# Modulated transformer block: causal attention, then a grouped mixture of experts

A Trainium2 kernel in raw Bass, and a series of changes to it. Each change is traced through the code, then its result is given.

The kernel runs 16 batches through five instruction streams in one block; `every_batch` peels the first and the last batch and loops over the rest. During the attention and the tail of batch `b` the engines also work through the expert units of batch `m = b - 1`: 16 experts times two halves of the sequence make 32 units, of which 20 are spread over the head pairs and 12 run in the tail. The tensor engine fills the PSUM banks, the scalar engine does the exponentials, the tanh and the rounding copies, the vector engine does row maxima and products, and the gpsimd engine forms the low part of `act` and adds the expert output to the stream. `act` and `a_part` have two slots indexed by `u % 2`. Within the batches, ordering between engines comes from semaphores whose target is `b * per + k`, so each such count grows over the batches and is never reset.

## The inputs

The reference program's inputs, by name, type and shape:

~~~text
L0_attn_x: float32 [16, 512, 256]
L0_attn_w_qkv: float32 [256, 768]
L0_attn_w_proj: float32 [256, 256]
L0_attn_b_proj: float32 [256]
L0_ffn_router_weight: float32 [16, 256]
L0_ffn_router_bias: float32 [16]
L0_ffn_w_gate: float32 [16, 128, 256]
L0_ffn_w_up: float32 [16, 128, 256]
L0_ffn_w_down: float32 [16, 256, 128]
L0_c: float32 [16, 256]
L0_wmod: float32 [256, 1536]
~~~

## The kernel

This version passes the check below. Parts that the changes do not touch are left out, as marked.

~~~python
from contextlib import ExitStack
import numpy as np
import concourse.bass as bass
from concourse import mybir
ALU = mybir.AluOpType
ACT = mybir.ActivationFunctionType
F32 = mybir.dt.float32
F32R = mybir.dt.float32r
BF16 = mybir.dt.bfloat16
AX_X = mybir.AxisListType.X
P = 128
BATCH, SEQ, DIM = 16, 512, 256
HEADS, HD = 16, 16
EXPERTS, INNER = 16, 128
GROUPS, TOP_GROUPS, TOP_K = 4, 2, 4
ROUTED_SCALE = 2.5
EPS = 1e-5
TILES = SEQ // P
KC = DIM // P
PAIRS = HEADS // 2
STRIP = 64
MROW = 48
OG = 4
SCALE = HD ** -0.5
NEG = -1e9
S_FILLS = 7
T_FILLS = 3
KT_AT = {0: 0, 1: SEQ, 3: SEQ + 3 * P, 2: 2 * SEQ}
PROBS = 2 * SEQ + 2 * P
ROUTER_STEPS = 36
EXPERT_W = 2 * KC * INNER + DIM
PRODUCTS = ((0, 0), (0, 1), (1, 0))
HALF = SEQ // 2
UNITS = 2 * EXPERTS
IN_TAIL = 12
class Signal:
    def __init__(self, sem, per):
        self.sem, self.per = sem, per
    def at(self, b, k):
        return b * self.per + k
def wait(eng, signal, b, k):
    value = signal.at(b, k)
    if isinstance(value, int) and value <= 0:
        return
    eng.wait_ge(signal.sem, value)
def wait_apart(eng, signal, b, k, passed):
    wait(eng, signal, b, k)
    eng.sem_inc(passed.sem, 1)
def build(nc, x, wqkv, wproj, bproj, rw, rbias, wex, ct, wmod, cosq, sinq, tril_bias, ident, pick, out):
    with ExitStack() as ctx:
        def sb(name, shape, dt=F32):
            return ctx.enter_context(nc.sbuf_tensor(name, shape, dt))
        def ps(name, shape):
            return ctx.enter_context(nc.psum_tensor(name, shape, F32))
        def signal(name, per):
            return Signal(ctx.enter_context(nc.semaphore(name)), per)
# ... lines 57 to 75 left out
        QT = sb("QT", [P, PAIRS, SEQ], F32R)
        KT = sb("KT", [P, PAIRS, SEQ], F32R)
        V = sb("V", [P, TILES, HEADS, HD + 1])
        probs = sb("probs", [P, 2, PROBS])
        OT = sb("OT", [P, HEADS // OG, SEQ])
# ... lines 81 to 100 left out
        QS, KS = stacks[:, 0], stacks[:, 1]
# ... lines 102 to 105 left out
        R = work[:, :, :].rearrange("p s n -> p (s n)").rearrange("p (i n) -> p i n", i=16)
        w_mod = [flat[:, 0:6 * DIM], OT[:, :, :].rearrange("p g n -> p (g n)")[:, 0:6 * DIM]]
        c_sb, c_e, c_d, c_r, c_s = (flat[:, 6 * DIM + i * 32:6 * DIM + i * 32 + 32] for i in range(5))
        gfin = flat[0:BATCH, 6 * DIM + 160:9 * DIM + 160].rearrange("p (t n) -> p t n", t=3)
        g16, sg16 = work[0:BATCH, 0, :], work[0:BATCH, 1, :]
        b16 = o_tok[0:BATCH, 0, :]
        stage = [t[:, :, :].rearrange("p t d -> p (t d)")[:, 0:EXPERT_W] for t in (x1, x1_prev)]
        ps_s = ps("ps_s", [P, 2, SEQ])
        ps_t = ps("ps_t", [P, 2, SEQ])
        ps_o = ps("ps_o", [P, SEQ])
        ps_g = ps("ps_g", [P, SEQ])
        ps_y = ps("ps_y", [P, SEQ])
        ps_c = ps("ps_c", [P, SEQ])
        gate_dram = nc.dram_tensor("gate_dram", (BATCH, 3, DIM), F32).ap()
        weights_in = signal("weights_in", 0)
        consts_in = signal("consts_in", 0)
        mod_in = signal("mod_in", 0)
        expert_in = [signal(f"expert_in{i}", 0) for i in range(2)]
        w_high_done = signal("w_high_done", 0)
        w_low_done = signal("w_low_done", 0)
        setup_v = signal("setup_v", 0)
        o_cleared = signal("o_cleared", 0)
        setup_p = signal("setup_p", 0)
        setup_a = signal("setup_a", 0)
        setup_t = signal("setup_t", 0)
        gates_out = signal("gates_out", 0)
        x_loaded = signal("x_loaded", 16)
        xres_loaded = signal("xres_loaded", 16)
        prev_copied = signal("prev_copied", 16)
        gates_loaded = signal("gates_loaded", 32)
        gateb_loaded = signal("gateb_loaded", 16)
# ... lines 137 to 140 left out
        pv_done = signal("pv_done", HEADS)
        g_done, u_done, c_done = (signal(n, UNITS) for n in ("g_done", "u_done", "c_done"))
        d_done = signal("d_done", UNITS)
        h1_tr = signal("h1_tr", KC)
        o_tr = signal("o_tr", TILES)
# ... lines 146 to 153 left out
        ot_ready = signal("ot_ready", HEADS // OG)
        tanh_done = signal("tanh_done", UNITS)
        a_high_done = signal("a_high_done", UNITS)
        a_low_done = signal("a_low_done", UNITS)
        h2_high = signal("h2_high", KC)
        h2_low = signal("h2_low", KC)
        h1_ready = signal("h1_ready", KC)
        rounded = signal("rounded", 2 * TILES)
        v_ready = signal("v_ready", TILES)
        on_ready = signal("on_ready", 2)
        stack_ready = signal("stack_ready", 4 * TILES)
        h2_ready = signal("h2_ready", KC)
        rexp_done = signal("rexp_done", 1)
        ct_ready = signal("ct_ready", 1)
        s_used = signal("s_used", PAIRS * S_FILLS)
        m_high = signal("m_high", PAIRS)
        m_ready = signal("m_ready", PAIRS)
        gt_done, gu_done, a_ready = (signal(n, UNITS) for n in ("gt_done", "gu_done", "a_ready"))
        ln1 = signal("ln1", 4)
        ln2 = signal("ln2", 4)
        mod_a = signal("mod_a", 1)
        mod_b = signal("mod_b", 1)
        linv = signal("linv", TILES)
        o_tok_ready = signal("o_tok_ready", TILES)
        roped = signal("roped", TILES)
        low_ready = signal("low_ready", TILES)
        ga_mul = signal("ga_mul", 2)
# ... lines 181 to 191 left out
        LAST = BATCH - 1
        def every_batch(eng, first, middle, last):
            first(0)
            with eng.Fori(1, LAST) as b:
                middle(b)
            last(LAST)
        block = ctx.enter_context(nc.Block())
        def after_pair(p):
            first = (5 * p + 1) // 2
            return list(range(first, (5 * p + 6) // 2))
        assert [u for p in range(PAIRS) for u in after_pair(p)] == list(range(UNITS - IN_TAIL))
        @block.sync
        def _(sp):
            def dram_x(b):
                return x[b].rearrange("(t p) d -> p t d", p=P)
            def gate_rows(b, lo, hi):
                src = gate_dram[b, lo:hi, :]
                return bass.AP(src.tensor, src.offset, [[0, P], [DIM, hi - lo], [1, DIM]]) if isinstance(b, int) \
                    else gate_dram[bass.ds(b, 1), lo:hi, :].broadcast_to([P, hi - lo, DIM])
            sp.dma_start(x_in[:], dram_x(0)).then_inc(x_loaded.sem, 16)
            sp.dma_start(c_sb, ct).then_inc(mod_in.sem, 16)
            for c in range(KC):
                sp.dma_start(w_mod[c], wmod[:, c, :]).then_inc(mod_in.sem, 16)
            sp.dma_start(b16, bproj.broadcast_to([BATCH, DIM])).then_inc(mod_in.sem, 16)
            sp.dma_start(idn[:], ident).then_inc(consts_in.sem, 16)
            sp.dma_start(cos_t[:], cosq).then_inc(consts_in.sem, 16)
            sp.dma_start(sin_t[:], sinq).then_inc(consts_in.sem, 16)
            sp.dma_start(mask[:], tril_bias).then_inc(consts_in.sem, 16)
            sp.dma_start(pick_f[:], pick).then_inc(consts_in.sem, 16)
            sp.dma_start(rb[:], rbias.broadcast_to([P, EXPERTS])).then_inc(consts_in.sem, 16)
            sp.dma_start(w_qkv[:], wqkv).then_inc(weights_in.sem, 16)
            sp.dma_start(w_proj[:], wproj).then_inc(weights_in.sem, 16)
# ... lines 224 to 233 left out
            def set_aside(b):
                wait(sp, x1_ready, b, 2)
                wait(sp, ln2, b, 4)
                wait(sp, stored, b - 1, 32)
                sp.dma_start(x1_prev[:], x1[:]).then_inc(prev_copied.sem, 16)
                wait(sp, y_ready, b - 1, 2)
                sp.dma_start(gate_b[:], gate_rows(b, 1, 2).rearrange("p o d -> p (o d)")).then_inc(gateb_loaded.sem, 16)
            def store(b):
                dst = out[b].rearrange("(t p) d -> p t d", p=P)
                for f in range(2):
                    wait(sp, out_ready, b, f + 1)
                    sp.dma_start(dst[:, 2 * f:2 * f + 2, :], x1_prev[:, 2 * f:2 * f + 2, :]).then_inc(stored.sem, 16)
# ... lines 246 to 262 left out
            store(LAST)
            sp.wait_ge(stored.sem, 32 * BATCH)
        @block.tensor
        def _(pe):
            mm = nc.tensor.matmul
            def fill_s(b, p, k):
                f = p * S_FILLS + k
                wait(pe, s_used, b, f - 1)
                bank = ps_s[:, f % 2, :]
                if k == S_FILLS - 1:
                    wait(pe, m_ready, b, p + 1)
                    for t in range(TILES):
                        ins = nc.tensor.transpose(bank[:, t * P:(t + 1) * P], mt[:, t, :], idn[:])
                else:
                    r0 = STRIP * (k // 3)
                    for qt, at, n in (((3, 0, SEQ),), ((2, 0, 3 * P),), ((0, 0, 2 * P), (1, 2 * P, 2 * P)))[k % 3]:
                        ins = mm(bank[:, at:at + n], QT[r0:r0 + MROW, p, qt * P:(qt + 1) * P],
                                 KT[r0:r0 + MROW, p, 0:n], start=True, stop=True)
                ins.then_inc(s_filled.sem, 1)
            def fill_t(b, h, k):
                f = h * T_FILLS + k
                if k == 0 and h % 2 == 0:
                    wait(pe, s_used, b, (h // 2 + 1) * S_FILLS)
                wait(pe, exp_done, b, f - 1)
                if f < 2:
                    wait(pe, ct_ready, b - 1, 1)
                bank = ps_t[:, f % 2, :]
                r0, p = STRIP * (h % 2), h // 2
                for kt, at, q0 in (((0, 0, 0),), ((3, 2 * P, 2 * P), (1, 0, P)), ((2, 0, 2 * P),))[k]:
                    ins = mm(bank[:, at:at + SEQ - q0], KT[r0:r0 + STRIP, p, kt * P:(kt + 1) * P],
                             QT[r0:r0 + STRIP, p, q0:SEQ], start=True, stop=True)
                ins.then_inc(t_filled.sem, 1)
            def values(b, h):
# ... lines 296 to 302 left out
                for kt in range(TILES):
                    n = SEQ - kt * P
                    ins = mm(ps_o[r0:r0 + HD + 1, kt * P:SEQ], V[:, kt, h, :], probs[:, h % 2, KT_AT[kt]:KT_AT[kt] + n],
                             start=kt == 0, stop=kt == TILES - 1)
                ins.then_inc(pv_done.sem, 1)
            def gate_or_up(b, u, which):
                e, t0 = u % EXPERTS, HALF * (u // EXPERTS)
                n = 0
                for c in range(KC):
                    w0 = (KC * which + c) * INNER
                    for a, x_ in PRODUCTS:
                        n += 1
                        ins = mm(ps_g[:, which * HALF:(which + 1) * HALF], w_part[a][:, e, w0:w0 + INNER],
                                 h2_part[x_][:, c, t0:t0 + HALF], start=n == 1, stop=n == KC * len(PRODUCTS))
                ins.then_inc((g_done, u_done)[which].sem, 1)
            def gate(b, u):
                if u == 0:
                    wait(pe, h2_low, b, KC)
                wait(pe, gu_done, b, u)
                gate_or_up(b, u, 0)
            def up(b, u):
                wait(pe, tanh_done, b, u + 1)
                wait(pe, gt_done, b, u + 1)
                gate_or_up(b, u, 1)
            def weight(b, u):
                if u == 0:
                    wait(pe, ct_ready, b, 1)
                wait(pe, a_ready, b, u)
                t0 = HALF * (u // EXPERTS)
                mm(ps_c[:, 0:HALF], pick_r[:, u % EXPERTS:u % EXPERTS + 1].broadcast_to([2 * EXPERTS, P]),
                   cT[:, t0:t0 + HALF], start=True, stop=True).then_inc(c_done.sem, 1)
            def down(b, u):
                e = u % EXPERTS
                wait(pe, a_low_done, b, u + 1)
                if e == 0:
                    if u:
                        wait(pe, y_ready, b, 1)
                    else:
                        wait(pe, y_ready, b - 1, 2)
                for t in range(2):
                    for n, (a, w) in enumerate(PRODUCTS):
                        ins = mm(ps_y[:, t * DIM:(t + 1) * DIM], a_part[a][:, u % 2, t * P:(t + 1) * P],
                                 w_part[w][:, e, 2 * KC * INNER:EXPERT_W], start=e == 0 and t == 0 and n == 0,
                                 stop=e == EXPERTS - 1 and n == len(PRODUCTS) - 1, skip_group_check=True)
                ins.then_inc(d_done.sem, 1)
            def unit(b, u):
                gate(b, u)
                up(b, u)
                weight(b, u)
                if u:
                    down(b, u - 1)
            def attention(b, moe):
                m = b - 1
                wait(pe, stack_ready, b, 4 * TILES)
                for k in range(S_FILLS):
                    fill_s(b, 0, k)
                for p in range(PAIRS):
                    h0, h1, more = 2 * p, 2 * p + 1, p + 1 < PAIRS
                    u = after_pair(p)
                    if more:
                        fill_s(b, p + 1, 0)
                    fill_t(b, h0, 0)
                    if moe:
                        gate(m, u[0])
                    if more:
                        fill_s(b, p + 1, 1)
                    fill_t(b, h0, 1)
                    if moe:
                        up(m, u[0])
                    if more:
                        fill_s(b, p + 1, 2)
                    fill_t(b, h0, 2)
                    if more:
                        fill_s(b, p + 1, 3)
                    if moe:
                        weight(m, u[0])
                        if u[0]:
                            down(m, u[0] - 1)
                    if more:
                        fill_s(b, p + 1, 4)
                    if p:
                        values(b, h0 - 1)
                    if more:
                        fill_s(b, p + 1, 5)
                    fill_t(b, h1, 0)
                    if moe:
                        gate(m, u[1])
                    fill_t(b, h1, 1)
                    if moe:
                        up(m, u[1])
                    fill_t(b, h1, 2)
                    if moe:
                        weight(m, u[1])
                        down(m, u[1] - 1)
                    if more:
                        fill_s(b, p + 1, 6)
                    values(b, h0)
                    if moe:
                        for v in u[2:]:
                            unit(m, v)
                values(b, HEADS - 1)
            def h1_transposes(b):
                wait(pe, ln1, b, 4)
                for c in range(KC):
                    bank = ps_s[:, c, :]
                    for t in range(TILES):
                        ins = nc.tensor.transpose(bank[:, t * P:(t + 1) * P], x_in[:, t, c * P:(c + 1) * P], idn[:])
                    ins.then_inc(h1_tr.sem, 1)
# ... lines 411 to 437 left out
            def o_transposes(b, t):
                if t == 0:
                    wait(pe, ot_ready, b, HEADS // OG)
                if t:
                    wait(pe, o_tok_ready, b, t)
                for g in range(HEADS // OG):
                    ins = nc.tensor.transpose(ps_o[:, g * P:(g + 1) * P], OT[:, g, t * P:(t + 1) * P], idn[:])
                ins.then_inc(o_tr.sem, 1)
            def on_transposes(b, f):
                wait(pe, o_tok_ready, b, TILES)
# ... lines 448 to 476 left out
            def weight_transposes(b):
                wait(pe, router, b, ROUTER_STEPS)
                for t in range(TILES):
                    ins = nc.tensor.transpose(ps_o[0:2 * EXPERTS, t * P:(t + 1) * P], cs[:, t, :], idn[:])
                ins.then_inc(c_tr.sem, 1)
            def tail(b, moe, more):
                n, m = b + 1, b - 1
                def units(*us):
                    if moe:
                        for u in us:
                            unit(m, UNITS - IN_TAIL + u)
# ... lines 488 to 522 left out
                if moe:
                    down(m, UNITS - 1)
                h2_transposes(b, 0)
                if more:
                    stack(n, 3)
                h2_transposes(b, 1)
                logits(b)
                weight_transposes(b)
            pe.wait_ge(mod_in.sem, 64)
            pe.wait_ge(setup_v.sem, 3)
            scT = c_s.rearrange("p (c b) -> p c b", c=KC)
            for i, (a, col) in enumerate([(1, 0), (1, 1), (0, 0), (0, 1), (4, 0), (4, 1), (3, 0), (3, 1)]):
                for c in range(KC):
                    ins = mm(ps_c[:, i * BATCH:(i + 1) * BATCH], w_mod[c][:, a * DIM + col * P:a * DIM + (col + 1) * P],
                             scT[:, c, :], start=c == 0, stop=c == KC - 1)
            ins.then_inc(setup_t.sem, 1)
            pe.wait_ge(o_cleared.sem, 1)
            for i, a in enumerate((2, 5)):
                for c in range(KC):
                    ins = mm(ps_o[0:BATCH, i * DIM:(i + 1) * DIM], scT[:, c, :], w_mod[c][:, a * DIM:(a + 1) * DIM],
                             start=c == 0, stop=c == KC - 1)
            ins.then_inc(setup_t.sem, 1)
            pe.wait_ge(consts_in.sem, 96)
            pe.wait_ge(weights_in.sem, 48)
            h1_transposes(0)
            for t in range(TILES):
# ... lines 549 to 551 left out
            def batch(b, moe, more):
                attention(b, moe)
                tail(b, moe, more)
            every_batch(pe, lambda b: batch(b, False, True), lambda b: batch(b, True, True),
                        lambda b: batch(b, True, False))
            for u in range(UNITS):
# ... lines 558 to 560 left out
        def _(ac):
            def copy(dst, src):
                return nc.scalar.activation(dst, src, ACT.Copy)
            def exps(b, h, k):
                f = h * T_FILLS + k
                wait(ac, t_filled, b, f + 1)
                if k == 0:
                    wait(ac, pv_done, b, h - 1)
                at, n = ((0, SEQ), (SEQ, SEQ), (2 * SEQ, 2 * P))[k]
                nc.scalar.activation(probs[:, h % 2, at:at + n], ps_t[:, f % 2, 0:n], ACT.Exp, scale=SCALE)\
                    .then_inc(exp_done.sem, 1)
            def high(b, u):
                wait(ac, a_ready, b, u + 1)
                if u >= 2:
                    wait(ac, d_done, b, u - 1)
                else:
                    wait(ac, d_done, b - 1, UNITS)
                copy(a_part[0][:, u % 2, :], act[:, u % 2, :]).then_inc(a_high_done.sem, 1)
            def tanh(b, u):
                wait(ac, g_done, b, u + 1)
                if u >= 2:
                    wait(ac, a_low_done, b, u - 1)
                else:
                    wait(ac, a_low_done, b - 1, UNITS)
                nc.scalar.activation(act[:, u % 2, :], ps_g[:, 0:HALF], ACT.Tanh, scale=0.5).then_inc(tanh_done.sem, 1)
            def unit(b, u):
                if u:
                    high(b, u - 1)
                tanh(b, u)
            def o_out(b, g):
                wait(ac, pv_done, b, OG * (g + 1))
                wait(ac, stack_tr, b, 4 * TILES)
                copy(OT[:, g, :], ps_o[:]).then_inc(ot_ready.sem, 1)
            def attention(b, moe):
                m = b - 1
                for p in range(PAIRS):
                    u = after_pair(p)
                    exps(b, 2 * p, 0)
                    if moe:
                        unit(m, u[0])
                    exps(b, 2 * p, 1)
                    exps(b, 2 * p, 2)
                    if p and (2 * p - 1) % OG == OG - 1:
                        o_out(b, (2 * p - 1) // OG)
                    exps(b, 2 * p + 1, 0)
                    if moe:
                        unit(m, u[1])
                    exps(b, 2 * p + 1, 1)
                    exps(b, 2 * p + 1, 2)
                    if moe:
                        for v in u[2:]:
                            unit(m, v)
                o_out(b, HEADS // OG - 1)
# ... lines 614 to 620 left out
            def v_out(b, t):
                wait(ac, qkv_done, b, t + 1)
                wait(ac, pv_done, b - 1, HEADS)
                copy(V[:, t, :, 0:HD], ps_s[:, 1, (t % 2) * DIM:(t % 2 + 1) * DIM].rearrange("p (h d) -> p h d", d=HD))\
                    .then_inc(v_ready.sem, 1)
            def round_qk(b, t):
                wait(ac, rope_sum, b, t + 1)
                wait(ac, stack_tr, b, 4 * t)
                if t == 0:
                    wait(ac, o_tr, b - 1, TILES)
                src = work[:, 0, :].rearrange("p (s h d) -> p s h d", s=2, d=HD)
                for i, (dst, step) in enumerate(((QS, 2), (KS, 1))):
                    view = dst[:, :, 0:MROW].rearrange("p h (s d) -> p s h d", d=HD)[:, 0:step + 1:step]
                    nc.scalar.activation(view.bitcast(F32R), src[:, i:i + 1].broadcast_to([P, 2, HEADS, HD]), ACT.Copy)\
                        .then_inc(rounded.sem, 1)
            def stack_out(b, t):
                for k in range(4):
                    f = 4 * t + k
                    wait(ac, stack_tr, b, f + 1)
                    if t == 0 and k == 0:
                        wait(ac, t_filled, b - 1, HEADS * T_FILLS)
                    dst = (QT, KT)[k // 2][:, 4 * (k % 2):4 * (k % 2) + 4, t * P:(t + 1) * P]
                    copy(dst, ps_t[:, f % 2, :].rearrange("p (j n) -> p j n", j=4)).then_inc(stack_ready.sem, 1)
            def on_out(b, f):
                wait(ac, on_tr, b, f + 1)
                src = ps_o[:].rearrange("p (t c n) -> p c t n", t=2, c=KC)
                dst = onT[:, :, 2 * f * P:(2 * f + 2) * P].rearrange("p c (t n) -> p c t n", t=2)
                copy(dst, src).then_inc(on_ready.sem, 1)
            def h2_out(b, c):
                if c == 0:
                    wait(ac, mod_b, b, 1)
                    if not (isinstance(b, int) and b == LAST):
                        wait(ac, qkv_done, b + 1, TILES)
                    wait(ac, u_done, b - 1, UNITS)
                wait(ac, h2_tr, b, c + 1)
                nc.scalar.activation(h2T[:, c, :], ps_o[:], ACT.Identity,
                                     scale=modB[:, c:c + 1], bias=modB[:, 2 + c:3 + c]).then_inc(h2_ready.sem, 1)
                wait(ac, h2_ready, b, c + 1)
                copy(h2_part[0][:, c, :], h2T[:, c, :]).then_inc(h2_high.sem, 1)
            def tail(b, moe, more):
                n, m = b + 1, b - 1
                def units(*us):
                    if moe:
                        for u in us:
                            unit(m, UNITS - IN_TAIL + u)
                if more:
                    h1_out(n)
                units(0)
                if more:
                    v_out(n, 0)
                units(1, 2)
                if more:
                    round_qk(n, 0)
                on_out(b, 0)
                if more:
                    stack_out(n, 0)
                units(3)
                if more:
                    v_out(n, 1)
                    round_qk(n, 1)
                units(4)
                on_out(b, 1)
# ... lines 683 to 685 left out
                if more:
                    v_out(n, 2)
                    round_qk(n, 2)
                units(6, 7)
                if more:
                    stack_out(n, 2)
                units(8, 9)
                if more:
                    v_out(n, 3)
                    round_qk(n, 3)
                units(10, 11)
                if moe:
                    high(m, UNITS - 1)
                h2_out(b, 0)
                if more:
                    stack_out(n, 3)
                h2_out(b, 1)
                wait(ac, logits_done, b, 1)
                nc.scalar.activation(R[:, 0, :], ps_o[:, 0:TILES * EXPERTS], ACT.Exp, scale=-1.0)\
                    .then_inc(rexp_done.sem, 1)
                wait(ac, c_tr, b, 1)
                wait(ac, c_done, b - 1, UNITS)
                copy(cT[:], ps_o[0:2 * EXPERTS, :]).then_inc(ct_ready.sem, 1)
            ac.wait_ge(mod_in.sem, 64)
            nc.scalar.activation(c_e, c_sb, ACT.Exp, scale=-1.0).then_inc(setup_a.sem, 1)
            ac.wait_ge(setup_p.sem, 5)
            ac.wait_ge(gates_out.sem, 16)
            h1_out(0)
            for t in range(TILES):
                v_out(0, t)
                round_qk(0, t)
                stack_out(0, t)
            for e in range(EXPERTS):
                ac.wait_ge(expert_in[e % 2].sem, 16 * (e // 2 + 1))
                copy(w_part[0][:, e, :], stage[e % 2]).then_inc(w_high_done.sem, 1)
            def batch(b, moe, more):
                attention(b, moe)
                tail(b, moe, more)
# ... lines 724 to 729 left out
        def _(ve):
# ... lines 731 to 741 left out
            def maxima(b, p):
                wait(ve, s_used, b, p * S_FILLS + 6)
                wait(ve, s_filled, b, p * S_FILLS)
                src = mmax[:, 2 * p:2 * p + 2, :]
                dst = mt[:, :, :].rearrange("p t (h r) -> p h t r", h=2)
                high, low = dst[:, :, :, MROW:MROW + 1], dst[:, :, :, MROW + 1:MROW + 2]
                src = src.unsqueeze(3)
                ts(high.bitcast(F32R), src, -1.0, None, ALU.mult).then_inc(m_high.sem, 1)
                wait(ve, m_high, b, p + 1)
                stt(out=low.bitcast(F32R).rearrange("p h t o -> p h (t o)"), in0=src.rearrange("p h t o -> p h (t o)"),
                    scalar=-1.0, in1=high.rearrange("p h t o -> p h (t o)"), op0=ALU.mult, op1=ALU.subtract)\
                    .then_inc(m_ready.sem, 1)
            def maxima_in(b, p):
                f = p * S_FILLS + S_FILLS - 1
                wait(ve, s_filled, b, f + 1)
                tt(QT[:, p, :], ps_s[:, f % 2, :], QT[:, p, :].bitcast(F32), ALU.add).then_inc(s_used.sem, 1)
            def gate_tanh(b, u):
                wait(ve, tanh_done, b, u + 1)
                buf = act[:, u % 2, :]
                stt(out=buf, in0=buf, scalar=1.0, in1=ps_g[:, 0:HALF], op0=ALU.add, op1=ALU.mult)\
                    .then_inc(gt_done.sem, 1)
            def gate_up(b, u):
                wait(ve, u_done, b, u + 1)
                wait(ve, gt_done, b, u + 1)
                buf = act[:, u % 2, :]
                tt(buf, buf, ps_g[:, HALF:SEQ], ALU.mult).then_inc(gu_done.sem, 1)
            def weigh(b, u):
                wait(ve, c_done, b, u + 1)
                wait(ve, gu_done, b, u + 1)
                buf = act[:, u % 2, :]
                tt(buf, buf, ps_c[:, 0:HALF], ALU.mult).then_inc(a_ready.sem, 1)
                if u % EXPERTS == 0 and u:
                    scaled(b, 0)
            def unit(b, u):
                gate_tanh(b, u)
                gate_up(b, u)
                weigh(b, u)
            def scaled(b, f):
                wait(ve, d_done, b, EXPERTS * (f + 1))
                if f == 0:
                    wait(ve, gateb_loaded, b, 16)
                    wait(ve, out_ready, b - 1, 2)
                else:
                    wait(ve, out_ready, b, 1)
                tt(y_sb[:, :].rearrange("p (t d) -> p t d", t=2), ps_y[:].rearrange("p (t d) -> p t d", t=2),
                   gate_b[:, :].unsqueeze(1).broadcast_to([P, 2, DIM]), ALU.mult).then_inc(y_ready.sem, 1)
            def norm(b, src, dst, sig, rs, first):
                if first:
                    for t in range(TILES):
                        ins = nc.vector.bn_stats(stats[:, t, :], src[:, t, :])
                    ins.then_inc(sig.sem, 1)
                    wait_apart(ve, sig, b, 1, ve_passed)
# ... lines 794 to 803 left out
            def norm1(b, first):
                if first:
                    wait(ve, x_loaded, b, 16)
                    wait(ve, rstd2, b - 2, 1)
                norm(b, x_in, x_in, ln1, rstd1, first)
            def attention(b, moe, more):
                m = b - 1
                def reds(*ks):
                    if p + 1 < PAIRS:
                        for k in ks:
                            row_max(b, p + 1, k)
                for k in range(S_FILLS - 1):
                    row_max(b, 0, k)
                maxima(b, 0)
                maxima_in(b, 0)
                for p in range(PAIRS):
                    u = after_pair(p)
                    reds(0, 1)
                    if moe:
                        gate_tanh(m, u[0])
                    reds(2, 3)
                    if moe:
                        gate_up(m, u[0])
                    reds(4)
                    if moe:
                        weigh(m, u[0])
                    reds(5)
                    if p + 1 < PAIRS:
                        maxima(b, p + 1)
                    if moe:
                        gate_tanh(m, u[1])
                        gate_up(m, u[1])
                        weigh(m, u[1])
                    if p + 1 < PAIRS:
                        maxima_in(b, p + 1)
                    if moe:
                        for v in u[2:]:
                            unit(m, v)
                    if more and p == 2:
                        norm1(b + 1, True)
                    if more and p == 4:
                        norm1(b + 1, False)
                    if more and p == 5:
                        wait(ve, h1_ready, b, KC)
                        nc.vector.tensor_copy(modA[:], mods_of(b + 1, 0)).then_inc(mod_a.sem, 1)
                    if p == 5:
                        wait(ve, h2_ready, b - 1, KC)
                        nc.vector.tensor_copy(modB[:], mods_of(b, 4)).then_inc(mod_b.sem, 1)
            def mods_of(b, lo):
                if isinstance(b, int):
                    return mods[:, b, lo:lo + 4]
                return mods[:, bass.ds(b, 1), lo:lo + 4].rearrange("p o n -> p (o n)")
            def o_token(b, t):
                wait(ve, o_tr, b, t + 1)
                wait(ve, on_tr, b - 1, 2)
                src = ps_o[:].rearrange("p (h r) -> p h r", r=32)
                nc.vector.reciprocal(lin[:, t % 2, :].unsqueeze(2), src[:, :, HD:HD + 1]).then_inc(linv.sem, 1)
                wait(ve, linv, b, t + 1)
                tt(o_tok[:, t, :].rearrange("p (h d) -> p h d", d=HD), src[:, :, 0:HD],
                   lin[:, t % 2, :].unsqueeze(2).broadcast_to([P, HEADS, HD]), ALU.mult).then_inc(o_tok_ready.sem, 1)
            def rope(b, t):
                wait(ve, qkv_done, b, t + 1)
# ... lines 866 to 871 left out
                tt(work[:, 0, :].rearrange("p (g d) -> p g d", d=HD // 2),
                   ps_s[:, 0, :].rearrange("p (g d) -> p g d", d=HD // 2),
                   cos_t[:, t:t + 1, :].broadcast_to([P, 4 * HEADS, HD // 2]), ALU.mult)
                tt(c, src[:, :, ::-1, :], sin_t[:, t:t + 1, :, :].broadcast_to(full), ALU.mult).then_inc(roped.sem, 1)
            def low_qk(b, t):
                wait(ve, rounded, b, 2 * t + 2)
                src = work[:, 0, :].rearrange("p (s h d) -> p s h d", s=2, d=HD)
                tt(QS[:, :, HD:2 * HD].bitcast(F32R), src[:, 0], QS[:, :, 0:HD], ALU.subtract)
                tt(KS[:, :, 2 * HD:3 * HD].bitcast(F32R), src[:, 1], KS[:, :, 0:HD], ALU.subtract)\
                    .then_inc(low_ready.sem, 1)
            def residual(b, f):
# ... lines 883 to 886 left out
                t1 = y_sb[:, :].rearrange("p (t d) -> p t d", t=2)
                tt(view, view, gates[:, 1:2, :].broadcast_to([P, 2, DIM]), ALU.add).then_inc(xg_add.sem, 1)
                wait(ve, proj_done, b, f + 1)
                wait(ve, x1_ready, b, f)
                wait(ve, out_ready, b - 1, 1)
                tt(t1, ps_o[:].rearrange("p (t d) -> p t d", t=2), gates[:, 0:1, :].broadcast_to([P, 2, DIM]),
                   ALU.mult).then_inc(ga_mul.sem, 1)
                wait(ve, ga_mul, b, f + 1)
                wait(ve, xg_add, b, f + 1)
                tt(view, view, t1, ALU.add).then_inc(x1_ready.sem, 1)
            def h2_rest(b, c):
                wait(ve, h2_high, b, c + 1)
                tt(h2_part[1][:, c, :], h2T[:, c, :], h2_part[0][:, c, :].bitcast(F32), ALU.subtract)\
                    .then_inc(h2_low.sem, 1)
            def route(b):
                k = [0]
                def step(ins, then=wait):
                    k[0] += 1
                    ins.then_inc(router.sem, 1)
                    then(ve, router, b, k[0])
                G = GROUPS
# ... lines 908 to 970 left out
                def units(*us):
                    if moe:
                        for u in us:
                            unit(m, UNITS - IN_TAIL + u)
# ... lines 975 to 1005 left out
                    rope(n, 3)
                units(10, 11)
                if moe:
                    scaled(m, 1)
                if more:
                    low_qk(n, 3)
                h2_rest(b, 0)
                h2_rest(b, 1)
                route(b)
            nc.vector.memset(ps_o[:], 0.0).then_inc(o_cleared.sem, 1)
            ve.wait_ge(setup_a.sem, 1)
            ts(c_d, c_e, 1.0, None, ALU.add).then_inc(setup_v.sem, 1)
            ve.wait_ge(setup_v.sem, 1)
            nc.vector.reciprocal(c_r, c_d).then_inc(setup_v.sem, 1)
            ve.wait_ge(setup_v.sem, 2)
            tt(c_s, c_r, c_sb, ALU.mult).then_inc(setup_v.sem, 1)
            ve.wait_ge(setup_t.sem, 1)
            src = ps_c[:, 0:8 * BATCH].rearrange("p (i b) -> p b i", i=8)
            for i, add in enumerate((1.0, 0.0, 1.0, 0.0)):
                ins = ts(mods[:, :, 2 * i:2 * i + 2], src[:, :, 2 * i:2 * i + 2], add, None, ALU.add)
            ins.then_inc(setup_v.sem, 1)
            ve.wait_ge(setup_t.sem, 2)
            ts(g16, ps_o[0:BATCH, :], 0.0, 2.0, ALU.is_ge, ALU.mult).then_inc(setup_v.sem, 1)
            ve.wait_ge(setup_v.sem, 5)
            ts(g16, g16, -1.0, None, ALU.add).then_inc(setup_v.sem, 1)
            ts(sg16, ps_o[0:BATCH, :], -1.0, None, ALU.mult).then_inc(setup_v.sem, 1)
            ve.wait_ge(setup_v.sem, 7)
            stt(out=sg16, in0=sg16, scalar=0.25, in1=ps_o[0:BATCH, :], op0=ALU.max, op1=ALU.max).then_inc(setup_v.sem, 1)
            ve.wait_ge(setup_v.sem, 8)
            tt(gfin[:, 0:2, :].rearrange("p t n -> p (t n)"), g16, sg16, ALU.mult).then_inc(setup_v.sem, 1)
            ve.wait_ge(setup_v.sem, 9)
            tt(gfin[:, 2, :], gfin[:, 0, :], b16, ALU.mult).then_inc(setup_v.sem, 1)
            ve.wait_ge(consts_in.sem, 96)
            ve.wait_ge(setup_v.sem, 10)
            nc.vector.tensor_copy(pick_r[:], pick_f[:]).then_inc(setup_v.sem, 1)
            nc.vector.memset(pfx[:], 0.0).then_inc(setup_v.sem, 1)
            ve.wait_ge(setup_v.sem, 12)
            ve.wait_ge(setup_p.sem, 5)
            norm1(0, True)
            norm1(0, False)
            nc.vector.tensor_copy(modA[:], mods[:, 0, 0:4]).then_inc(mod_a.sem, 1)
            for t in range(TILES):
                rope(0, t)
# ... lines 1049 to 1053 left out
            def batch(b, moe, more):
                attention(b, moe, more)
                tail(b, moe, more)
# ... lines 1057 to 1062 left out
        def _(po):
            def mask_probs(b, h):
                wait_apart(po, exp_done, b, T_FILLS * (h + 1), po_passed)
                buf = probs[:, h % 2, :]
                a = bass.AP(buf.tensor, buf.offset, [buf.ap[0], [SEQ, 3], [1, P]])
# ... lines 1068 to 1072 left out
            def rope_add(b, t):
                wait(po, roped, b, t + 1)
                po.tensor_tensor(work[:, 0, :], work[:, 0, :], work[:, 1, :], ALU.add).then_inc(rope_sum.sem, 1)
            def inv_std(b, sig, rs):
                wait(po, sig, b, 3)
                po.tensor_tensor(rstd[:], vare[:], half[:], ALU.pow).then_inc(rs.sem, 1)
            def low(b, u):
                wait(po, a_high_done, b, u + 1)
                po.tensor_tensor(a_part[1][:, u % 2, :], act[:, u % 2, :], a_part[0][:, u % 2, :].bitcast(F32),
                                 ALU.subtract).then_inc(a_low_done.sem, 1)
                if u == EXPERTS:
                    add_stream(b, 0)
            def add_stream(b, f):
                if f == 0:
                    wait(po, prev_copied, b, 16)
                wait(po, y_ready, b, f + 1)
                x_ = x1_prev[:, 2 * f:2 * f + 2, :].rearrange("p t d -> p (t d)")
                po.tensor_tensor(x_, x_, y_sb[:], ALU.add).then_inc(out_ready.sem, 1)
            def stack_constants(b):
                wait_apart(po, o_tr, b - 1, TILES, po_passed)
                po.memset(QS[:, :, MROW:STRIP], 0.0).then_inc(consts_set.sem, 1)
                po.memset(KS[:, :, MROW:MROW + 2], 1.0).then_inc(consts_set.sem, 1)
                po.memset(KS[:, :, MROW + 2:STRIP], 0.0).then_inc(consts_set.sem, 1)
            def attention(b, moe, more):
                m = b - 1
                for p in range(PAIRS):
                    u = after_pair(p)
                    if moe and u[0]:
                        low(m, u[0] - 1)
                    mask_probs(b, 2 * p)
                    if moe:
                        low(m, u[1] - 1)
                    mask_probs(b, 2 * p + 1)
                    if moe:
                        for v in u[2:]:
                            low(m, v - 1)
                    if more and p == 3:
                        inv_std(b + 1, ln1, rstd1)
            def tail(b, moe, more):
                n, m = b + 1, b - 1
                def units(*us):
                    if moe:
                        for u in us:
                            low(m, UNITS - IN_TAIL + u - 1)
# ... lines 1117 to 1133 left out
                if moe:
                    low(m, UNITS - 1)
                    add_stream(m, 1)
            po.memset(V[:, :, :, HD:HD + 1], 1.0).then_inc(setup_p.sem, 1)
            po.memset(mt[:], 0.0).then_inc(setup_p.sem, 1)
            po.memset(half[:], -0.5).then_inc(setup_p.sem, 1)
            po.memset(before[:], 1.0).then_inc(setup_p.sem, 1)
            po.wait_ge(setup_p.sem, 4)
            bv = before[:, :].rearrange("p (t g o) -> p t g o", t=TILES, g=GROUPS)
            po.affine_select(out=bv, in_=bv, compare_op=ALU.is_gt, fill=0.0, base=0,
                             pattern=[[0, TILES], [1, GROUPS], [-1, GROUPS]], channel_multiplier=0).then_inc(setup_p.sem, 1)
            inv_std(0, ln1, rstd1)
            po.wait_ge(setup_t.sem, 2)
            stack_constants(0)
            for t in range(TILES):
                rope_add(0, t)
            def batch(b, moe, more):
                attention(b, moe, more)
                tail(b, moe, more)
# ... lines 1153 to 1157 left out
def kernel(L0_attn_x, L0_attn_w_qkv, L0_attn_w_proj, L0_attn_b_proj, L0_ffn_router_weight, L0_ffn_router_bias,
# ... lines 1159 to 1161 left out
    def rows(w):
        w = np.asarray(w)
        return w.reshape(KC, P, w.shape[1]).transpose(1, 0, 2)
# ... lines 1165 to 1192 left out
    args = {n: nc.dram_tensor(n, a.shape, mybir.dt.from_np(a.dtype), kind="ExternalInput").ap() for n, a in arrays.items()}
    y = nc.dram_tensor("y", (BATCH, SEQ, DIM), F32, kind="ExternalOutput").ap()
# ... lines 1195 to 1198 left out
~~~

## The check

Each version is built for the chip and then run in the instruction-level simulator with its race detector on. The run must end, and the outputs must be finite and agree with the reference within bounds. A version can fail by a data race (a PSUM bank conflict among them), a semaphore race, a deadlock, NaN or inf, wrong values, a read of memory that it has not written, or a refusal by the build. The simulator fills memory that was never written with NaN and refuses most reads of bytes that still belong to an earlier tile.

## Change 1, to the kernel above

~~~diff
--- before.py
+++ after.py
@@ -115,7 +115,7 @@
         ps_o = ps("ps_o", [P, SEQ])
         ps_g = ps("ps_g", [P, SEQ])
         ps_y = ps("ps_y", [P, SEQ])
-        ps_c = ps("ps_c", [P, SEQ])
+        ps_u = ps("ps_u", [P, SEQ])
         gate_dram = nc.dram_tensor("gate_dram", (BATCH, 3, DIM), F32).ap()
         weights_in = signal("weights_in", 0)
         consts_in = signal("consts_in", 0)
@@ -168,7 +168,7 @@
         s_used = signal("s_used", PAIRS * S_FILLS)
         m_high = signal("m_high", PAIRS)
         m_ready = signal("m_ready", PAIRS)
-        gt_done, gu_done, a_ready = (signal(n, UNITS) for n in ("gt_done", "gu_done", "a_ready"))
+        gt_done, gw_done, a_ready = (signal(n, UNITS) for n in ("gt_done", "gw_done", "a_ready"))
         ln1 = signal("ln1", 4)
         ln2 = signal("ln2", 4)
         mod_a = signal("mod_a", 1)
@@ -312,24 +312,23 @@
                     w0 = (KC * which + c) * INNER
                     for a, x_ in PRODUCTS:
                         n += 1
-                        ins = mm(ps_g[:, which * HALF:(which + 1) * HALF], w_part[a][:, e, w0:w0 + INNER],
+                        ins = mm((ps_g, ps_u)[which][:, 0:HALF], w_part[a][:, e, w0:w0 + INNER],
                                  h2_part[x_][:, c, t0:t0 + HALF], start=n == 1, stop=n == KC * len(PRODUCTS))
                 ins.then_inc((g_done, u_done)[which].sem, 1)
             def gate(b, u):
                 if u == 0:
                     wait(pe, h2_low, b, KC)
-                wait(pe, gu_done, b, u)
+                wait(pe, gw_done, b, u)
+                weight(b, u)
                 gate_or_up(b, u, 0)
             def up(b, u):
-                wait(pe, tanh_done, b, u + 1)
-                wait(pe, gt_done, b, u + 1)
+                wait(pe, a_ready, b, u)
                 gate_or_up(b, u, 1)
             def weight(b, u):
                 if u == 0:
                     wait(pe, ct_ready, b, 1)
-                wait(pe, a_ready, b, u)
                 t0 = HALF * (u // EXPERTS)
-                mm(ps_c[:, 0:HALF], pick_r[:, u % EXPERTS:u % EXPERTS + 1].broadcast_to([2 * EXPERTS, P]),
+                mm(ps_g[:, HALF:SEQ], pick_r[:, u % EXPERTS:u % EXPERTS + 1].broadcast_to([2 * EXPERTS, P]),
                    cT[:, t0:t0 + HALF], start=True, stop=True).then_inc(c_done.sem, 1)
             def down(b, u):
                 e = u % EXPERTS
@@ -348,7 +347,6 @@
             def unit(b, u):
                 gate(b, u)
                 up(b, u)
-                weight(b, u)
                 if u:
                     down(b, u - 1)
             def attention(b, moe):
@@ -375,7 +373,6 @@
                     if more:
                         fill_s(b, p + 1, 3)
                     if moe:
-                        weight(m, u[0])
                         if u[0]:
                             down(m, u[0] - 1)
                     if more:
@@ -392,7 +389,6 @@
                         up(m, u[1])
                     fill_t(b, h1, 2)
                     if moe:
-                        weight(m, u[1])
                         down(m, u[1] - 1)
                     if more:
                         fill_s(b, p + 1, 6)
@@ -533,7 +529,7 @@
             scT = c_s.rearrange("p (c b) -> p c b", c=KC)
             for i, (a, col) in enumerate([(1, 0), (1, 1), (0, 0), (0, 1), (4, 0), (4, 1), (3, 0), (3, 1)]):
                 for c in range(KC):
-                    ins = mm(ps_c[:, i * BATCH:(i + 1) * BATCH], w_mod[c][:, a * DIM + col * P:a * DIM + (col + 1) * P],
+                    ins = mm(ps_u[:, i * BATCH:(i + 1) * BATCH], w_mod[c][:, a * DIM + col * P:a * DIM + (col + 1) * P],
                              scT[:, c, :], start=c == 0, stop=c == KC - 1)
             ins.then_inc(setup_t.sem, 1)
             pe.wait_ge(o_cleared.sem, 1)
@@ -760,22 +756,22 @@
                 buf = act[:, u % 2, :]
                 stt(out=buf, in0=buf, scalar=1.0, in1=ps_g[:, 0:HALF], op0=ALU.add, op1=ALU.mult)\
                     .then_inc(gt_done.sem, 1)
+            def weigh(b, u):
+                wait(ve, c_done, b, u + 1)
+                wait(ve, gt_done, b, u + 1)
+                buf = act[:, u % 2, :]
+                tt(buf, buf, ps_g[:, HALF:SEQ], ALU.mult).then_inc(gw_done.sem, 1)
             def gate_up(b, u):
                 wait(ve, u_done, b, u + 1)
-                wait(ve, gt_done, b, u + 1)
+                wait(ve, gw_done, b, u + 1)
                 buf = act[:, u % 2, :]
-                tt(buf, buf, ps_g[:, HALF:SEQ], ALU.mult).then_inc(gu_done.sem, 1)
-            def weigh(b, u):
-                wait(ve, c_done, b, u + 1)
-                wait(ve, gu_done, b, u + 1)
-                buf = act[:, u % 2, :]
-                tt(buf, buf, ps_c[:, 0:HALF], ALU.mult).then_inc(a_ready.sem, 1)
+                tt(buf, buf, ps_u[:, 0:HALF], ALU.mult).then_inc(a_ready.sem, 1)
                 if u % EXPERTS == 0 and u:
                     scaled(b, 0)
             def unit(b, u):
                 gate_tanh(b, u)
+                weigh(b, u)
                 gate_up(b, u)
-                weigh(b, u)
             def scaled(b, f):
                 wait(ve, d_done, b, EXPERTS * (f + 1))
                 if f == 0:
@@ -823,17 +819,17 @@
                         gate_tanh(m, u[0])
                     reds(2, 3)
                     if moe:
+                        weigh(m, u[0])
+                    reds(4)
+                    if moe:
                         gate_up(m, u[0])
-                    reds(4)
-                    if moe:
-                        weigh(m, u[0])
                     reds(5)
                     if p + 1 < PAIRS:
                         maxima(b, p + 1)
                     if moe:
                         gate_tanh(m, u[1])
+                        weigh(m, u[1])
                         gate_up(m, u[1])
-                        weigh(m, u[1])
                     if p + 1 < PAIRS:
                         maxima_in(b, p + 1)
                     if moe:
@@ -1020,7 +1016,7 @@
             ve.wait_ge(setup_v.sem, 2)
             tt(c_s, c_r, c_sb, ALU.mult).then_inc(setup_v.sem, 1)
             ve.wait_ge(setup_t.sem, 1)
-            src = ps_c[:, 0:8 * BATCH].rearrange("p (i b) -> p b i", i=8)
+            src = ps_u[:, 0:8 * BATCH].rearrange("p (i b) -> p b i", i=8)
             for i, add in enumerate((1.0, 0.0, 1.0, 0.0)):
                 ins = ts(mods[:, :, 2 * i:2 * i + 2], src[:, :, 2 * i:2 * i + 2], add, None, ALU.add)
             ins.then_inc(setup_v.sem, 1)
~~~

The change writes each unit's routing weight into the second half of `ps_g` ahead of the gate product, moves the up product to `ps_u`, which replaces `ps_c`, and swaps the order of `weigh` and `gate_up`. Two things are to be checked: whether PE's writes to `ps_g` stay clear of every read of either half, and whether `a_ready` alone protects `ps_u` from being overwritten early by `up`.

`ps_g` is `[P, SEQ]` in F32, 2048 bytes per partition: one bank for both halves. For unit `u` PE waits for `gw_done` at `u`, runs `weight` into `ps_g[:, HALF:SEQ]`, then six gate matmuls into the other half, the last raising `g_done`. Matmuls complete in program order (the Trainium skill, TensorE page), so `tanh`, waiting for `g_done`, reads after both writes. `gate_tanh` follows `tanh_done`, and `weigh` follows `gt_done` and raises `gw_done`. PE's next write therefore follows all three reads. The gate's `start=n == 1` clears bits across the bank, not data (the Trainium skill, PSUM page), so the weights survive.

In the unit loop `ps_u` is written by `up` and read only by `gate_up`, which raises `a_ready`. `up` of unit `u` waits for `a_ready` at `u`, so units 0 to `u - 1` have been read; at `u == 0` the target covers every earlier batch. Setup's read into `mods` is finished at `ve.wait_ge(setup_v.sem, 5)`, ahead of the `h2_low` that the first `gate` needs. `a_ready` is enough for this separate bank.

Verdict: it passes the check.

Result: the version passed the check.

## Change 2, on top of change 1

~~~diff
--- before.py
+++ after.py
@@ -329,7 +329,7 @@
                     wait(pe, ct_ready, b, 1)
                 t0 = HALF * (u // EXPERTS)
                 mm(ps_g[:, HALF:SEQ], pick_r[:, u % EXPERTS:u % EXPERTS + 1].broadcast_to([2 * EXPERTS, P]),
-                   cT[:, t0:t0 + HALF], start=True, stop=True).then_inc(c_done.sem, 1)
+                   cT[:, t0:t0 + HALF], start=True, stop=True)
             def down(b, u):
                 e = u % EXPERTS
                 wait(pe, a_low_done, b, u + 1)
~~~

The change drops `.then_inc(c_done.sem, 1)` from the matmul in `weight` that writes the routing weights into `ps_g[:, HALF:SEQ]`. Two things are to be checked: whether the wait on `c_done` in `weigh` can be met for every unit, and whether the scalar engine's wait on `c_done` before the copy into `cT` can be met in every batch.

`weigh` opens with `wait(ve, c_done, b, u + 1)`, a target of 32 × `m` + `u` + 1. The only increment of `c_done` stood on the matmul in `weight`; with it gone the semaphore stays 0. Units begin in batch 1 with `m = 0`, so the vector engine passes `gate_tanh(m, 0)` and then stops in `weigh(m, 0)`, which asks for 1. The matmul does run, ahead of the gate matmuls, but the wait tests the count alone.

The stop spreads. `gw_done` stays 0, so PE finishes `gate(m, 0)` and `up(m, 0)` and parks in `gate(m, 1)`, which needs 1. `a_ready` stays 0, so the scalar engine parks in `high(m, 0)`, and the gpsimd engine parks in `low(m, 0)` for `a_high_done`.

The scalar engine's `wait(ac, c_done, b - 1, UNITS)` has target −32 + 32 = 0 in batch 0 and returns at once. In batch 1 the target is 32, which cannot be met either. That wait lies in `tail`, behind the attention where the engine is already parked.

Verdict: it deadlocks.

Result: the version deadlocked.

~~~text
DeadlockException: Deadlock detected!
simulate(): machine quiescent with 20 timeline(s) still parked — deadlock:
  The program has branches, so an instruction said to be still to come may never run.
  Core 0: DVE is stuck at I-6632 (EventSemaphore, just before kernel.py:763): c_done (Sem125) is 0 and must be >= 1. Nothing found on this core adds to it.
  Core 0: SP is stuck at I-9102 (FusedRegOps, just before kernel.py:245): out_ready (Sem174) is 0 and must be >= 1. PL I-8765 (TensorTensor, kernel.py:1086) would add
~~~

## Change 3, to the kernel above

~~~diff
--- before.py
+++ after.py
@@ -124,7 +124,6 @@
         w_high_done = signal("w_high_done", 0)
         w_low_done = signal("w_low_done", 0)
         setup_v = signal("setup_v", 0)
-        o_cleared = signal("o_cleared", 0)
         setup_p = signal("setup_p", 0)
         setup_a = signal("setup_a", 0)
         setup_t = signal("setup_t", 0)
@@ -536,7 +535,6 @@
                     ins = mm(ps_c[:, i * BATCH:(i + 1) * BATCH], w_mod[c][:, a * DIM + col * P:a * DIM + (col + 1) * P],
                              scT[:, c, :], start=c == 0, stop=c == KC - 1)
             ins.then_inc(setup_t.sem, 1)
-            pe.wait_ge(o_cleared.sem, 1)
             for i, a in enumerate((2, 5)):
                 for c in range(KC):
                     ins = mm(ps_o[0:BATCH, i * DIM:(i + 1) * DIM], scT[:, c, :], w_mod[c][:, a * DIM:(a + 1) * DIM],
@@ -574,14 +572,14 @@
                 if u >= 2:
                     wait(ac, d_done, b, u - 1)
                 else:
-                    wait(ac, d_done, b - 1, UNITS)
+                    wait(ac, d_done, b - 1, UNITS - 1 + u)
                 copy(a_part[0][:, u % 2, :], act[:, u % 2, :]).then_inc(a_high_done.sem, 1)
             def tanh(b, u):
                 wait(ac, g_done, b, u + 1)
                 if u >= 2:
                     wait(ac, a_low_done, b, u - 1)
                 else:
-                    wait(ac, a_low_done, b - 1, UNITS)
+                    wait(ac, a_low_done, b - 1, UNITS - 1 + u)
                 nc.scalar.activation(act[:, u % 2, :], ps_g[:, 0:HALF], ACT.Tanh, scale=0.5).then_inc(tanh_done.sem, 1)
             def unit(b, u):
                 if u:
@@ -668,9 +666,8 @@
                 units(0)
                 if more:
                     v_out(n, 0)
+                    round_qk(n, 0)
                 units(1, 2)
-                if more:
-                    round_qk(n, 0)
                 on_out(b, 0)
                 if more:
                     stack_out(n, 0)
@@ -1012,7 +1009,6 @@
                 h2_rest(b, 0)
                 h2_rest(b, 1)
                 route(b)
-            nc.vector.memset(ps_o[:], 0.0).then_inc(o_cleared.sem, 1)
             ve.wait_ge(setup_a.sem, 1)
             ts(c_d, c_e, 1.0, None, ALU.add).then_inc(setup_v.sem, 1)
             ve.wait_ge(setup_v.sem, 1)
@@ -1089,7 +1085,7 @@
                 x_ = x1_prev[:, 2 * f:2 * f + 2, :].rearrange("p t d -> p (t d)")
                 po.tensor_tensor(x_, x_, y_sb[:], ALU.add).then_inc(out_ready.sem, 1)
             def stack_constants(b):
-                wait_apart(po, o_tr, b - 1, TILES, po_passed)
+                wait(po, o_tr, b - 1, TILES)
                 po.memset(QS[:, :, MROW:STRIP], 0.0).then_inc(consts_set.sem, 1)
                 po.memset(KS[:, :, MROW:MROW + 2], 1.0).then_inc(consts_set.sem, 1)
                 po.memset(KS[:, :, MROW + 2:STRIP], 0.0).then_inc(consts_set.sem, 1)
~~~

The change removes the `ps_o` memset with `o_cleared`, lowers two previous-batch waits to `UNITS - 1 + u`, moves `round_qk(n, 0)` ahead of `units(1, 2)`, and uses plain `wait` in `stack_constants`. Two things are to be checked: whether the lowered counts cover the last use of each `a_part` and `act` slot, and whether every `ps_o` row that `o_out` copies has been written.

`high` and `tanh` use slot `u % 2`. For `u == 0` the new count is 31, which covers units 0 to 30 of the previous batch, and unit 30 is the last in slot 0. For `u == 1` it is 32, covering unit 31, the last in slot 1. `d_done` follows the reads of `a_part`, and `a_low_done` the last read of `act`, so the counts cover both buffers. These waits first run in batch 1.

`o_out` executes `copy(OT[:, g, :], ps_o[:])`, all 128 rows. `values` writes `HD + 1` = 17 rows per head, and `o_token` reads heads at a pitch of 32 (`r=32`), so four heads cover rows 0 to 16 of each 32-row block. Setup's gate matmuls wrote `ps_o[0:BATCH, ...]`, rows 0 to 15, already among those. The deleted memset was the write that reached the other 15 rows of each block, 60 in all. In batch 0, at `p` = 2, `o_out(b, 0)` waits for four heads and then reads those 60 unwritten rows. A chip would copy whatever an earlier kernel left there (the Trainium skill, PSUM page).

Verdict: it reads memory that it has not written, or goes out of bounds.

Result: the version read memory that it had not written, or went out of bounds.

~~~text
RuntimeError: Attempt to read data for psum tensor ps_o (id: 3) accessed memory that's partially uninitialized
~~~
